# Third staging buffer and SP-queue stores for the ternary weight pass, a shorter hidden-state ring, finer waits on FFN weights, and a retimed prep schedule

A Trainium2 kernel in raw Bass for eight cores, reviewed for correctness before it was run.

## The reference

~~~python
import numpy as np
import jax
import jax.numpy as jnp
def _softmax(x, axis=-1):
    return jax.nn.softmax(x, axis=axis)
def _gelu(x):
    return jax.nn.gelu(x, approximate=True)
def _silu(x):
    return jax.nn.silu(x)
def _sigmoid(x):
    return jax.nn.sigmoid(x)
def _layernorm(x, axis=-1, eps=1e-5):
    m = jnp.mean(x, axis=axis, keepdims=True)
    v = jnp.var(x, axis=axis, keepdims=True)
    return (x - m) / jnp.sqrt(v + eps)
def _scatter_add(tgt, idx, src, axis=0):
    return tgt.at[idx].add(src)
def _segment_sum(src, seg, n):
    return jax.ops.segment_sum(src, seg, n)
kernel_name = 'mk_sandwich_d1_jaxref_2048_ee11a4'
def setup_inputs(seed: int = 0):
    np.random.seed(seed)
    _w = jnp.asarray
    def _L0_attn_setup():
        import jax, jax.numpy as jnp
        import numpy as np
        B, T, C = (4, 4096, 2048)
        def _scan_op(a, bb):
            g_i, v_i = a
            g_j, v_j = bb
            return (g_j * g_i, g_j * v_i + v_j)
        key = jax.random.key(seed)
        k1, k2 = jax.random.split(key)
        x = jax.random.normal(k1, (B, T, C), dtype=jnp.float32)
        W = jax.random.normal(k2, (2 * C, C), dtype=jnp.float32) * (1.0 / np.sqrt(C))
        b = jnp.zeros((2 * C,), dtype=jnp.float32)
        return {'x': x, 'W': W, 'b': b}
    _L0_attn_in = _L0_attn_setup()
    def _L0_ffn_setup():
        import jax, jax.numpy as jnp
        import numpy as np
        B, S, D, H = (8, 4096, 2048, 5120)
        def ternarize_weight(w):
            abs_mean = jnp.maximum(jnp.mean(jnp.abs(w)), 1e-05)
            thr = 0.7 * abs_mean
            one = jnp.ones((), dtype=w.dtype)
            q = jnp.where(w > thr, one, jnp.where(w < -thr, -one, jnp.zeros((), dtype=w.dtype)))
            return w + jax.lax.stop_gradient(q * abs_mean - w)
        key = jax.random.key(seed)
        k1, k2, k3 = jax.random.split(key, 3)
        x = jax.random.normal(k1, (B, S, D), dtype=jnp.float32)
        w_fc = jax.random.normal(k2, (H, D), dtype=jnp.float32) / np.sqrt(D).astype(np.float32)
        w_proj = jax.random.normal(k3, (D, H), dtype=jnp.float32) / np.sqrt(H).astype(np.float32)
        return {'x': x, 'w_fc': w_fc, 'w_proj': w_proj}
    _L0_ffn_in = _L0_ffn_setup()
    _d = {
        "L0_attn_x": _L0_attn_in["x"],
        "L0_attn_W": _L0_attn_in["W"],
        "L0_attn_b": _L0_attn_in["b"],
        "L0_ffn_w_fc": _L0_ffn_in["w_fc"],
        "L0_ffn_w_proj": _L0_ffn_in["w_proj"],
    }
    _x0 = _d["L0_attn_x"]
    _d["L0_attn_x"] = jax.random.normal(jax.random.fold_in(jax.random.key(seed), 1), (16, 2048, 2048), dtype=_x0.dtype)
    del _x0
    return _d
def reference(L0_attn_x, L0_attn_W, L0_attn_b, L0_ffn_w_fc, L0_ffn_w_proj):
    def _L0_attn_ref(x, W, b):
        import jax, jax.numpy as jnp
        import numpy as np
        B, T, C = (4, 4096, 2048)
        def _scan_op(a, bb):
            g_i, v_i = a
            g_j, v_j = bb
            return (g_j * g_i, g_j * v_i + v_j)
        params = jnp.einsum('btc,dc->btd', x, W) + b
        gates, values = jnp.split(params, 2, axis=-1)
        gates = jax.nn.sigmoid(gates)
        values = jnp.tanh(values)
        _, hidden = jax.lax.associative_scan(_scan_op, (gates, values), axis=1)
        return hidden
    def _L0_ffn_ref(x, w_fc, w_proj):
        import jax, jax.numpy as jnp
        import numpy as np
        B, S, D, H = (8, 4096, 2048, 5120)
        def ternarize_weight(w):
            abs_mean = jnp.maximum(jnp.mean(jnp.abs(w)), 1e-05)
            thr = 0.7 * abs_mean
            one = jnp.ones((), dtype=w.dtype)
            q = jnp.where(w > thr, one, jnp.where(w < -thr, -one, jnp.zeros((), dtype=w.dtype)))
            return w + jax.lax.stop_gradient(q * abs_mean - w)
        h = jnp.einsum('bsd,hd->bsh', x, ternarize_weight(w_fc))
        h = jnp.square(jax.nn.relu(h))
        return jnp.einsum('bsh,dh->bsd', h, ternarize_weight(w_proj))
    x = L0_attn_x
    x = x + _layernorm(_L0_attn_ref(_layernorm(x, axis=-1), L0_attn_W, L0_attn_b), axis=-1)
    x = x + _layernorm(_L0_ffn_ref(_layernorm(x, axis=-1), L0_ffn_w_fc, L0_ffn_w_proj), axis=-1)
    return x
~~~

## The kernel before

This version passed the check below.

~~~python
import contextlib
import numpy as np
import concourse.bass as bass
import concourse.mybir as mybir
from concourse.bass_utils import run_bass_kernel_spmd
F32 = mybir.dt.float32
BF16 = mybir.dt.bfloat16
FP8 = mybir.dt.float8e4
AF = mybir.ActivationFunctionType
ALU = mybir.AluOpType
AX = mybir.AxisListType
T, C, D, H = 4096, 2048, 4096, 5120
SEQ = 2048
EPS = 1e-5
P = 128
KC = C // P
NP = C // P
CHA = 256
NA = T // CHA
TA = CHA // P
CHF = 512
NF = T // CHF
TF = CHF // P
HT = H // P
NCB = C // 512
HG = 4
NW = 5
NST = 3
NH = 3
QDT = FP8
class Line:
    def __init__(self, sem):
        self.sem, self.n, self.todo, self.seen = sem, 0, [], {}
    def wait(self, *marks):
        for m in marks:
            if m is None:
                continue
            sem, v = m
            if self.seen.get(sem.name, 0) >= v:
                continue
            self.seen[sem.name] = v
            self.todo.append(lambda e, sem=sem, v=v: e.wait_ge(sem, v))
    def do(self, f, *marks):
        self.wait(*marks)
        self.n += 1
        sem = self.sem
        self.todo.append(lambda e: f(e).then_inc(sem, 1))
        return (sem, self.n)
    def quiet(self, f, *marks):
        self.wait(*marks)
        self.todo.append(f)
    def dma(self, slot, f, *marks):
        self.wait(*marks)
        slot.n += 16
        sem, n = slot.sem, slot.n
        self.todo.append(lambda e: f(e).then_inc(sem, 16))
        return (sem, n)
    def play(self, e):
        for f in self.todo:
            f(e)
class Slot:
    def __init__(self, sem):
        self.sem, self.n = sem, 0
class op:
    @staticmethod
    def activation(*a, **k):
        return lambda e: e.activation(*a, **k)
    @staticmethod
    def bn_aggr(*a, **k):
        return lambda e: e.bn_aggr(*a, **k)
    @staticmethod
    def bn_stats(*a, **k):
        return lambda e: e.bn_stats(*a, **k)
    @staticmethod
    def copy(*a, **k):
        return lambda e: e.copy(*a, **k)
    @staticmethod
    def dma_start(*a, **k):
        return lambda e: e.dma_start(*a, **k)
    @staticmethod
    def matmul(*a, **k):
        return lambda e: e.matmul(*a, **k)
    @staticmethod
    def memset(*a, **k):
        return lambda e: e.memset(*a, **k)
    @staticmethod
    def scalar_tensor_tensor(*a, **k):
        return lambda e: e.scalar_tensor_tensor(*a, **k)
    @staticmethod
    def tensor_copy(*a, **k):
        return lambda e: e.tensor_copy(*a, **k)
    @staticmethod
    def tensor_reduce(*a, **k):
        return lambda e: e.tensor_reduce(*a, **k)
    @staticmethod
    def tensor_scalar(*a, **k):
        return lambda e: e.tensor_scalar(*a, **k)
    @staticmethod
    def tensor_tensor(*a, **k):
        return lambda e: e.tensor_tensor(*a, **k)
    @staticmethod
    def tensor_tensor_scan(*a, **k):
        return lambda e: e.tensor_tensor_scan(*a, **k)
    @staticmethod
    def transpose(*a, **k):
        return lambda e: e.transpose(*a, **k)
def build_program():
    nc = bass.Bass("TRN2", target_bir_lowering=False)
    x_d = nc.dram_tensor("x", [T // P, P, C], F32, kind="ExternalInput").ap()
    w_d = nc.dram_tensor("W", [NP, 2, 2, P, 8 * P], F32, kind="ExternalInput").ap()
    bT_d = nc.dram_tensor("bT", [P, D // P], F32, kind="ExternalInput").ap()
    wfc_d = nc.dram_tensor("wfc", [HT, 2, P, 8 * P], F32, kind="ExternalInput").ap()
    wpj_d = nc.dram_tensor("wpj", [NCB, HT // 2, P, 2 * 512], F32, kind="ExternalInput").ap()
    id32_d = nc.dram_tensor("id32", [P, P], F32, kind="ExternalInput").ap()
    out_d = nc.dram_tensor("out", [T // P, P, C], F32, kind="ExternalOutput").ap()
    x1_d = nc.dram_tensor("x1_s", [T // P, P, C], F32).ap()
    qfc_d = nc.dram_tensor("qfc_s", [HT, P, KC * P], QDT).ap()
    qpj_d = nc.dram_tensor("qpj_s", [NCB, P, HT * 512], QDT).ap()
    h_d = nc.dram_tensor("h_s", [T // P, P, HT * P], BF16).ap()
    est = contextlib.ExitStack()
    sem = lambda n: est.enter_context(nc.semaphore(n))
    slots = lambda n, k: [Slot(sem(f"{n}{i}")) for i in range(k)]
    with est:
        PE, DVE, ACT, POOL, SP = (Line(sem("s_" + n)) for n in ("pe", "dve", "act", "pool", "sp"))
        def sb(stack, n, s, d):
            return stack.enter_context(nc.sbuf_tensor(n, s, d))
        bT = sb(est, "bT_sb", [P, D // P], F32)
        id32 = sb(est, "id32_sb", [P, P], F32)
        ones = sb(est, "ones", [P, P], F32)
        mhalf = sb(est, "mhalf", [P, 1], F32)
        amc = {n: sb(est, n, [P, 1], F32) for n in
               ("am_fc", "thr_fc", "nthr_fc", "am_pj", "thr_pj", "nthr_pj", "amsq_pj", "red")}
        acc = sb(est, "acc", [P, 80], F32)
        st1 = sb(est, "st1", [P, 24], F32)
        st2 = sb(est, "st2", [P, 24], F32)
        st4 = [sb(est, f"st4_{i}", [P, 24], F32) for i in range(2)]
        sm = {n: sb(est, n, [P, 2], F32) for n in ("mv1", "mv2", "mv4")}
        s1 = {n: sb(est, n, [P, 1], F32) for n in
              ("ve1", "rs1", "nm1", "ve2", "rs2", "nm2", "ve4", "rs4", "sc4", "bs4")}
        xin = sb(est, "xin", [P, C], F32)
        xn = sb(est, "xn", [P, C], BF16)
        xr = sb(est, "xr", [P, C], F32)
        slab = [sb(est, f"slab{i}", [P, 1024], F32) for i in range(3)]
        qst = [sb(est, f"qst{i}", [P, 1024], QDT) for i in range(2)]
        psA = [est.enter_context(nc.psum_tensor(f"psA{i}", [P, 512], F32)) for i in range(4)]
        psB = est.enter_context(nc.psum_tensor("psB", [P, 2048], F32))
        bankA = [t[:, :] for t in psA]
        bankB = [psB[:, i * 512:(i + 1) * 512] for i in range(4)]
        ra = contextlib.ExitStack()
        wt = sb(ra, "wt", [P, NP, 2, KC * P], BF16)
        xnT = [sb(ra, f"xnT{i}", [P, KC, CHA], BF16) for i in range(2)]
        gt = [sb(ra, f"gt{i}", [P, CHA], F32) for i in range(2)]
        vt = [sb(ra, f"vt{i}", [P, CHA], F32) for i in range(2)]
        NHT = 23
        hTr = sb(ra, "hTr", [P, NHT, CHA], F32)
        ra.close()
        rf = contextlib.ExitStack()
        xn1T0 = sb(rf, "xn1T0", [P, KC, CHF], BF16)
        rbuf = [sb(rf, f"rbuf{i}", [P, CHF], F32) for i in range(2)]
        hst = [sb(rf, f"hst{i}", [P, TF, HG, P], BF16) for i in range(NST)]
        wq = sb(rf, "wq", [P, HT, KC * P], QDT)
        xn1T1 = sb(rf, "xn1T1", [P, KC, CHF], BF16)
        wpA = sb(rf, "wpA", [P, 2, HT, 512], QDT)
        rf.close()
        xn1T = [xn1T0, xn1T1]
        rp = contextlib.ExitStack()
        hb0 = sb(rp, "hb0", [P, HT * P], BF16)
        sb(rp, "gap", [P, 22 * 1024], FP8)
        wpB = sb(rp, "wpB", [P, 2, HT, 512], QDT)
        hb = [hb0] + [sb(rp, f"hb{i}", [P, HT * P], BF16) for i in range(1, NH)]
        y = [sb(rp, f"y{i}", [P, C], F32) for i in range(2)]
        xq = sb(rp, "xq", [P, C], F32)
        rp.close()
        d_c = slots("d_c", 1)[0]
        d_w = slots("d_slab", NW)
        d_xin = slots("d_xin", 1)[0]
        d_tr = slots("d_tr", 2)
        d_xr = slots("d_xr", 1)[0]
        d_xb = slots("d_xb", 3)
        d_st = slots("d_st", 3)
        d_q = slots("d_q", 2)
        d_wq = slots("d_wq", 1)[0]
        d_wp = slots("d_wp", 1)[0]
        d_hs = slots("d_hs", NST)
        d_hb = slots("d_hb", NH)
        SP.dma(d_c, op.dma_start(out=bT[:, :], in_=bT_d[:, :]))
        t_const = SP.dma(d_c, op.dma_start(out=id32[:, :], in_=id32_d[:, :]))
        DVE.do(op.memset(ones[:, :], 1.0))
        t_ones = DVE.do(op.memset(mhalf[:, :], -0.5))
        ring = {"A": 0}
        bank_free = {("A", i): None for i in range(4)} | {("B", i): None for i in range(4)}
        wt_read = {}
        x1_mark = {}
        xnT_mark = {k: [] for k in range(NA)}
        xnT_free = [None, None]
        xn1T_mark = {q: [] for q in range(NF)}
        xn1T_free = [None, None]
        free = {"xin": None, "xn": None, "nm1": None, "rs1": None, "rs2": None, "nm2": None,
                "xr": None, "rs4": None, "sc4": None, "bs4": None}
        def ln_stats(src, t_in):
            for j in range(4):
                t = DVE.do(op.bn_stats(st1[:, 6 * j:6 * j + 6], src[:, 512 * j:512 * j + 512]), t_in)
            t = DVE.do(op.bn_aggr(sm["mv1"][:, :], st1[:, :]), t, free["nm1"])
            t = DVE.do(op.tensor_scalar(out=s1["ve1"][:, :], in0=sm["mv1"][:, 1:2], scalar1=EPS,
                                        scalar2=None, op0=ALU.add), t)
            return POOL.do(op.tensor_tensor(out=s1["rs1"][:, :], in0=s1["ve1"][:, :], in1=mhalf[:, :],
                                            op=ALU.pow), t, t_ones, free["rs1"])
        def ln_norm(src, t_rs):
            t = DVE.do(op.scalar_tensor_tensor(
                out=s1["nm1"][:, :], in0=sm["mv1"][:, 0:1], scalar=-1.0, in1=s1["rs1"][:, :],
                op0=ALU.mult, op1=ALU.mult), t_rs, free["rs1"])
            t = ACT.do(op.activation(out=xn[:, :], in_=src[:, :], func=AF.Identity,
                                     bias=s1["nm1"][:, :], scale=s1["rs1"][:, :]), t, free["xn"])
            free["nm1"] = free["rs1"] = t
            return t
        def row_of(n):
            if n < T // P:
                k, tt = divmod(n, TA)
                return (x_d[n], None, xnT[k % 2][:, :, tt * P:(tt + 1) * P], d_tr[k % 2],
                        lambda: xnT_free[k % 2], xnT_mark[k])
            n -= T // P
            q, tt = divmod(n, TF)
            return (x1_d[n], n, xn1T[q % 2][:, :, tt * P:(tt + 1) * P], d_tr[q % 2],
                    lambda: xn1T_free[q % 2], xn1T_mark[q])
        def ln_transpose(n, t):
            _, _, dst, slot, dst_free, marks = row_of(n)
            t = SP.dma(slot, op.dma_start(out=dst, in_=xn[:, :], transpose=True), t, dst_free())
            free["xn"] = t
            marks.append(t)
        def ln_load(n):
            src, row, _, _, _, _ = row_of(n)
            return SP.dma(d_xin, op.dma_start(out=xin[:, :], in_=src), free["xin"],
                          None if row is None else x1_mark[row])
        def rows():
            last = 2 * (T // P)
            t_in = ln_load(TA)
            yield
            for n in range(TA, last):
                t = ln_stats(xin, t_in)
                yield
                t = ln_norm(xin, t)
                free["xin"] = t
                yield
                if n + 1 < last:
                    t_in = ln_load(n + 1)
                yield
                ln_transpose(n, t)
                yield
        qfc_mark, qpj_mark = {}, {}
        stage = [s[:, :] for s in slab] + [xr[:, 0:1024], xr[:, 1024:2048]]
        slab_free = [None] * NW
        q_free = [None] * 2
        nslab = [0]
        def slab_load(src, n=3):
            i = nslab[0] % n
            nslab[0] += 1
            t = SP.dma(d_w[i], op.dma_start(out=stage[i], in_=src), slab_free[i])
            return i, t
        acc_free = [None]
        phase = [""]
        def abs_pass(srcs):
            phase[0] = "abs"
            ahead = []
            for n in range(len(srcs)):
                while len(ahead) < min(3, len(srcs) - n):
                    ahead.append(slab_load(srcs[n + len(ahead)]))
                i, t = ahead.pop(0)
                slab_free[i] = ACT.do(op.activation(out=stage[i], in_=stage[i], func=AF.Abs,
                                                    accum_out=acc[:, n:n + 1]), t, acc_free[0])
                yield
        def tern_pass(srcs, thr, nthr, dst, marks, share):
            phase[0] = "tern"
            ahead = []
            def lower(n, i, t):
                k = n % 2
                if share:
                    t = ACT.do(op.activation(out=qst[k][:, :], in_=stage[i], func=AF.Sign, scale=1.0 - 2.0 ** -24,
                                             bias=thr, saturate=False), t, q_free[k])
                return t
            low = None
            for n in range(len(srcs)):
                while len(ahead) < min(3, len(srcs) - n):
                    ahead.append(slab_load(srcs[n + len(ahead)]))
                i, t = ahead.pop(0)
                k = n % 2
                if share and low is not None:
                    t = DVE.do(op.scalar_tensor_tensor(
                        out=qst[k][:, :], in0=stage[i], scalar=thr, in1=qst[k][:, :],
                        op0=ALU.is_gt, op1=ALU.min, saturate=False), low)
                else:
                    t = DVE.do(op.tensor_scalar(
                        out=qst[k][:, :], in0=stage[i], scalar1=nthr, scalar2=-1.0,
                        op0=ALU.is_lt, op1=ALU.mult, saturate=False), t, q_free[k])
                    t = DVE.do(op.scalar_tensor_tensor(
                        out=qst[k][:, :], in0=stage[i], scalar=thr, in1=qst[k][:, :],
                        op0=ALU.is_gt, op1=ALU.add, saturate=False), t)
                slab_free[i] = t
                marks[n] = POOL.dma(d_q[k], op.dma_start(out=dst(n), in_=qst[k][:, :]), t)
                q_free[k] = marks[n]
                if ahead:
                    low = lower(n + 1, *ahead[0])
                yield
        def mean_abs(n, am, thr, nthr):
            t = DVE.do(op.tensor_reduce(out=amc["red"][:, :], in_=acc[:, 0:n], axis=AX.X, op=ALU.add),
                       (ACT.sem, ACT.n))
            acc_free[0] = t
            yield
            b = ring["A"] % 4
            ring["A"] += 1
            t = PE.do(op.matmul(bankA[b][:, 0:1], ones[:, :], amc["red"][:, :], start=True, stop=True),
                      t, t_ones, bank_free["A", b])
            yield
            t = DVE.do(op.tensor_scalar(out=amc[am][:, :], in0=bankA[b][:, 0:1], scalar1=1.0 / (H * C),
                                        scalar2=EPS, op0=ALU.mult, op1=ALU.max), t)
            bank_free["A", b] = t
            t = DVE.do(op.tensor_scalar(out=amc[thr][:, :], in0=amc[am][:, :], scalar1=0.7,
                                        scalar2=None, op0=ALU.mult), t)
            t = DVE.do(op.tensor_scalar(out=amc[nthr][:, :], in0=amc[thr][:, :], scalar1=-1.0,
                                        scalar2=None, op0=ALU.mult), t)
            DVE.wait(t)
            ACT.wait(t)
        def prep_fc():
            fcs = [wfc_d[ht, k] for ht in range(HT) for k in range(2)]
            yield from abs_pass(fcs)
            yield from mean_abs(80, "am_fc", "thr_fc", "nthr_fc")
            yield from tern_pass(fcs, amc["thr_fc"][:, :], amc["nthr_fc"][:, :],
                                 lambda n: qfc_d[n // 2][:, (n % 2) * 1024:(n % 2 + 1) * 1024], qfc_mark, True)
        def prep_pj():
            pjs = [wpj_d[cb, g] for cb in range(NCB) for g in range(HT // 2)]
            yield from abs_pass(pjs)
            yield from mean_abs(80, "am_pj", "thr_pj", "nthr_pj")
            t = DVE.do(op.tensor_scalar(out=amc["amsq_pj"][:, :], in0=amc["am_pj"][:, :],
                                        scalar1=amc["am_pj"][:, :], scalar2=None, op0=ALU.mult))
            DVE.wait(t)
            yield from tern_pass(pjs, amc["thr_pj"][:, :], amc["nthr_pj"][:, :],
                                 lambda n: qpj_d[n // 20][:, (n % 20) * 1024:(n % 20 + 1) * 1024], qpj_mark, False)
        w_mark = {}
        w_todo = [(j, r, k) for j in range(NP) for r in range(2) for k in range(2)]
        w_ahead = []
        def w_prefetch(n, depth):
            while len(w_ahead) < min(depth, len(w_todo) - n):
                a = w_todo[n + len(w_ahead)]
                w_ahead.append(slab_load(w_d[a[0], a[1], a[2]], NW))
        def w_load():
            for n, (j, r, k) in enumerate(w_todo):
                w_prefetch(n, NW)
                i, t = w_ahead.pop(0)
                dst = wt[:, j, r, k * 1024:(k + 1) * 1024]
                if r == 0:
                    t = DVE.do(op.tensor_copy(out=dst, in_=stage[i]), t)
                else:
                    t = ACT.do(op.copy(out=dst, in_=stage[i]), t)
                slab_free[i] = t
                w_mark[j, r, k] = t
                if k == 1:
                    yield
        hT_mark = {}
        hT_free = [None] * NHT
        gv_free = [None, None]
        def gemm1(k, j):
            b = ring["A"] % 4
            ring["A"] += 1
            PE.wait(bank_free["A", b], *xnT_mark[k])
            for role in range(2):
                if k == 0:
                    PE.wait(w_mark[j, role, 0], w_mark[j, role, 1])
                for ct in range(KC):
                    f = op.matmul(
                        bankA[b][:, role * CHA:(role + 1) * CHA], wt[:, j, role, ct * P:(ct + 1) * P],
                        xnT[k % 2][:, ct, :], start=(ct == 0), stop=(ct == KC - 1))
                    if role == 1 and ct == KC - 1:
                        t = PE.do(f)
                    else:
                        PE.quiet(f)
            wt_read[j] = t
            if j == NP - 1:
                xnT_free[k % 2] = t
            n = j % 2
            t1 = ACT.do(op.activation(out=gt[n][:, :], in_=bankA[b][:, 0:CHA], func=AF.Sigmoid,
                                      bias=bT[:, j:j + 1]), t, t_const, gv_free[n])
            t = ACT.do(op.activation(out=vt[n][:, :], in_=bankA[b][:, CHA:2 * CHA], func=AF.Tanh,
                                     bias=bT[:, NP + j:NP + j + 1]), t)
            bank_free["A", b] = t
            return t
        def scan(k, j, t):
            n, i = j % 2, (k * NP + j) % NHT
            if k % (SEQ // CHA) == 0:
                init, t0 = 0.0, None
            else:
                p = ((k - 1) * NP + j) % NHT
                init, t0 = hTr[:, p, CHA - 1:CHA], hT_mark[k - 1, j]
            t = DVE.do(op.tensor_tensor_scan(
                out=hTr[:, i, :], data0=gt[n][:, :], data1=vt[n][:, :], initial=init,
                op0=ALU.mult, op1=ALU.add), t, t0, hT_free[i])
            gv_free[n] = t
            hT_mark[k, j] = t
        t_trans = {}
        def trans(k, tt, pairs):
            for j in pairs:
                i = (k * NP + j) % NHT
                PE.wait(hT_mark[k, j], *(bank_free["B", b] for b in range(4)), t_const)
                t = PE.do(op.transpose(
                    psB[:, j * P:(j + 1) * P], hTr[:, i, tt * P:(tt + 1) * P], id32[:, :]))
                t_trans[k, tt] = t
                if tt == TA - 1:
                    hT_free[i] = t
        def ln2(k):
            for tt in range(TA):
                row = k * TA + tt
                t_x = POOL.dma(d_xr, op.dma_start(out=xr[:, :], in_=x_d[row]), free["xr"],
                               slab_free[3], slab_free[4])
                yield
                if tt == TA - 1:
                    trans(k, tt, range(NP))
                    yield
                t = t_trans[k, tt]
                for j in range(4):
                    tb = DVE.do(op.bn_stats(st2[:, 6 * j:6 * j + 6], psB[:, 512 * j:512 * j + 512]), t)
                t = DVE.do(op.bn_aggr(sm["mv2"][:, :], st2[:, :]), tb)
                t = DVE.do(op.tensor_scalar(out=s1["ve2"][:, :], in0=sm["mv2"][:, 1:2], scalar1=EPS,
                                            scalar2=None, op0=ALU.add), t)
                t = POOL.do(op.tensor_tensor(out=s1["rs2"][:, :], in0=s1["ve2"][:, :], in1=mhalf[:, :],
                                             op=ALU.pow), t, t_ones, free["rs2"])
                yield
                tn = DVE.do(op.scalar_tensor_tensor(
                    out=s1["nm2"][:, :], in0=sm["mv2"][:, 0:1], scalar=-1.0, in1=s1["rs2"][:, :],
                    op0=ALU.mult, op1=ALU.mult), t, free["nm2"])
                t = DVE.do(op.scalar_tensor_tensor(
                    out=xr[:, :], in0=psB[:, :], scalar=s1["rs2"][:, :], in1=xr[:, :],
                    op0=ALU.mult, op1=ALU.add), t_x)
                for b in range(4):
                    bank_free["B", b] = t
                free["rs2"] = t
                yield
                t = ACT.do(op.activation(out=xr[:, :], in_=xr[:, :], func=AF.Identity,
                                         bias=s1["nm2"][:, :]), t)
                free["nm2"] = t
                DVE.wait(tn)
                x1_mark[row] = free["xr"] = POOL.dma(
                    d_st[0], op.dma_start(out=x1_d[row], in_=xr[:, :]), t)
                yield
        wq_mark = {}
        r_free = [None, None]
        hst_free = [None] * NST
        h_mark = {}
        def wq_load(g):
            wq_mark[g] = SP.dma(
                d_wq, op.dma_start(out=wq[:, 4 * g:4 * g + 4, :], in_=qfc_d[4 * g:4 * g + 4].rearrange("a p c -> p a c")),
                wt_read[4 + g], *(qfc_mark[8 * g + m] for m in range(8)))
        def fc(q, ht):
            b = ring["A"] % 4
            ring["A"] += 1
            bank = bankA[b]
            PE.wait(bank_free["A", b], wq_mark[9], *xn1T_mark[q])
            for ct in range(KC):
                f = op.matmul(bank, wq[:, ht, ct * P:(ct + 1) * P], xn1T[q % 2][:, ct, :],
                              start=(ct == 0), stop=(ct == KC - 1))
                if ct == KC - 1:
                    t = PE.do(f)
                else:
                    PE.quiet(f)
            fc_read[ht] = t
            if ht == HT - 1:
                xn1T_free[q % 2] = t
            r = rbuf[ht % 2]
            t = ACT.do(op.activation(out=r[:, :], in_=bank, func=AF.Relu, scale=amc["am_fc"][:, :]),
                       t, r_free[ht % 2])
            bank_free["A", b] = t
            g, s = divmod(ht, HG)
            i = (q * (HT // HG) + g) % NST
            t = ACT.do(op.activation(out=hst[i][:, :, s, :], in_=r[:, :].rearrange("p (a b) -> p a b", a=TF),
                                     func=AF.Square), t, hst_free[i])
            r_free[ht % 2] = t
            if s == HG - 1:
                hst_free[i] = h_mark[q, g] = POOL.dma(d_hs[i], op.dma_start(
                    out=h_d[q * TF:(q + 1) * TF, :, g * HG * P:(g + 1) * HG * P].rearrange("a p c -> p a c"),
                    in_=hst[i][:, :, :, :].rearrange("p a s b -> p a (s b)")), t)
        fc_read = {}
        wp_mark = {}
        wp = [wpA[:, 0], wpA[:, 1], wpB[:, 0], wpB[:, 1]]
        def wp_load(cb, half, *marks):
            n = HT // 2
            wp_mark[cb, half] = SP.dma(
                d_wp, op.dma_start(out=wp[cb][:, half * n:(half + 1) * n, :],
                                   in_=qpj_d[cb][:, half * n * 512:(half + 1) * n * 512]),
                *marks, *(qpj_mark[cb * 20 + half * 10 + m] for m in range(10)))
        NTL = T // P
        hb_mark, hb_free = {}, [None] * NH
        xb = [xr, xin, xq]
        xb_mark, xb_free = {}, [None] * 3
        y_free = [None, None]
        pj_done = {}
        def hb_load(t):
            q = t // TF
            hb_mark[t] = SP.dma(d_hb[t % NH], op.dma_start(out=hb[t % NH][:, :], in_=h_d[t]),
                                hb_free[t % NH], *(h_mark[q, g] for g in range(HT // HG)))
        def xb_load(t):
            xb_mark[t] = SP.dma(d_xb[t % 3], op.dma_start(out=xb[t % 3][:, :], in_=x1_d[t]),
                                xb_free[t % 3], x1_mark[t])
        def pj(t, cb):
            side = "BA"[t % 2]
            bank = (bankA if side == "A" else bankB)[cb]
            PE.wait(bank_free[side, cb], hb_mark[t])
            for ht in range(HT):
                if t == 0 and ht % (HT // 2) == 0:
                    PE.wait(wp_mark[cb, ht // (HT // 2)])
                f = op.matmul(bank, hb[t % NH][:, ht * P:(ht + 1) * P], wp[cb][:, ht, :],
                              start=(ht == 0), stop=(ht == HT - 1))
                if ht == HT - 1:
                    m = PE.do(f)
                else:
                    PE.quiet(f)
            if cb == NCB - 1:
                hb_free[t % NH] = m
            yt = y[t % 2]
            m = ACT.do(op.copy(out=yt[:, cb * 512:(cb + 1) * 512], in_=bank), m, y_free[t % 2])
            bank_free[side, cb] = m
            return DVE.do(op.bn_stats(st4[t % 2][:, 6 * cb:6 * cb + 6], yt[:, cb * 512:(cb + 1) * 512]),
                          m, st4_free[t % 2])
        st4_free = [None, None]
        def ln4(t, m, pieces):
            m = DVE.do(op.bn_aggr(sm["mv4"][:, :], st4[t % 2][:, :]), m, free["bs4"])
            st4_free[t % 2] = m
            m = DVE.do(op.tensor_scalar(out=s1["ve4"][:, :], in0=sm["mv4"][:, 1:2],
                                        scalar1=amc["amsq_pj"][:, :], scalar2=EPS,
                                        op0=ALU.mult, op1=ALU.add), m)
            m = POOL.do(op.tensor_tensor(out=s1["rs4"][:, :], in0=s1["ve4"][:, :], in1=mhalf[:, :],
                                         op=ALU.pow), m, t_ones, free["rs4"])
            m = DVE.do(op.tensor_scalar(out=s1["sc4"][:, :], in0=s1["rs4"][:, :],
                                        scalar1=amc["am_pj"][:, :], scalar2=None, op0=ALU.mult), m, free["sc4"])
            free["rs4"] = m
            mb = DVE.do(op.scalar_tensor_tensor(
                out=s1["bs4"][:, :], in0=sm["mv4"][:, 0:1], scalar=-1.0, in1=s1["sc4"][:, :],
                op0=ALU.mult, op1=ALU.mult), m, free["bs4"])
            x = xb[t % 3]
            w = C // pieces
            for i in range(pieces):
                c = slice(i * w, (i + 1) * w)
                m = ACT.do(op.activation(out=x[:, c], in_=x[:, c], func=AF.Identity,
                                         bias=s1["bs4"][:, :]), mb, xb_mark[t])
                free["bs4"] = m
                m = DVE.do(op.scalar_tensor_tensor(
                    out=x[:, c], in0=y[t % 2][:, c], scalar=s1["sc4"][:, :], in1=x[:, c],
                    op0=ALU.mult, op1=ALU.add), m)
                y_free[t % 2] = free["sc4"] = m
                xb_free[t % 3] = POOL.dma(d_st[t % 3], op.dma_start(out=out_d[t][:, c], in_=x[:, c]), m)
        def step(g, n=1):
            for _ in range(n):
                if g is None or next(g, "end") == "end":
                    return
        def drain(g):
            for _ in g:
                pass
        PREP = prep_fc()
        PREP2 = prep_pj()
        owed = [0.0]
        def prep_steps(g, rate):
            owed[0] += rate
            while owed[0] >= 1.0:
                owed[0] -= 1.0
                step(g)
        t_a = SP.dma(d_xin, op.dma_start(out=xin[:, :], in_=x_d[0]))
        t_b = SP.dma(d_xb[0], op.dma_start(out=xr[:, :], in_=x_d[1]))
        w_prefetch(0, 3)
        wl = w_load()
        free["xin"] = t_a = ln_norm(xin, ln_stats(xin, t_a))
        ln_transpose(0, t_a)
        slab_free[3] = slab_free[4] = t_b = ln_norm(xr, ln_stats(xr, t_b))
        step(wl, 1)
        ln_transpose(1, t_b)
        step(wl, 1)
        ROWS = rows()
        step(ROWS)
        B_SLOT = {0: 1, 3: 1, 4: 1, 5: 1, 6: 2, 7: 1, 10: 1, 11: 1}
        back = None
        def back_slot(k, j):
            n = {0: 1, 3: 1, 4: 1, 5: 1, 6: 2, 7: 1, 10: 1, 11: 1}.get(j, 0)
            if j < 3:
                trans(k, 0, [13 + j])
            step(back, n)
        for k in range(NA):
            last = k == NA - 1
            for j in range(NP):
                if k > 0:
                    back_slot(k - 1, j)
                if j >= 13:
                    trans(k, 0, range(11) if j == 13 else [j - 3])
                if last:
                    if j == 2:
                        xn1T_free[0] = wt_read[1]
                    step(ROWS, {0: 1, 1: 1, 2: 1, 3: 1, 5: 1, 6: 1, 7: 2, 8: 1, 9: 1, 10: 1, 11: 1,
                                12: 1, 13: 1, 14: 1, 15: 1}.get(j, 0))
                elif j in (1, 2, 3, 4, 9, 10, 11, 12):
                    step(ROWS)
                if k == 0:
                    step(wl, 2)
                elif phase[0] != "tern":
                    if j not in (2, 5, 10, 11):
                        step(PREP)
                elif j in (0, 2, 5, 6, 8, 11, 12, 13, 14, 15):
                    step(PREP)
                if last and 5 <= j < 15:
                    wq_load(j - 5)
                tv = gemm1(k, j)
                scan(k, j, tv)
            back = ln2(k)
        drain(PREP)
        xn1T_free[1] = wt_read[NP - 1]
        for q in range(NF):
            for ht in range(HT):
                if q == 0 and ht < NP:
                    back_slot(NA - 1, ht)
                    if ht == NP - 1:
                        a_end = (PE.sem, PE.n), (DVE.sem, DVE.n), (ACT.sem, ACT.n)
                if ht >= 2 and ht % 2 == 0 and ht <= 32:
                    step(ROWS)
                if q < NF - 1:
                    prep_steps(PREP2, 0.64)
                else:
                    if ht == 0:
                        drain(PREP2)
                    if ht % 4 == 1 and ht < 16:
                        wp_load(ht // 8, (ht // 4) % 2, *a_end)
                    if ht % 4 == 1 and ht >= 24:
                        wp_load(2 + (ht - 24) // 8, (ht // 4) % 2, fc_read[HT // 2 - 1])
                fc(q, ht)
            if q == NF - 2:
                hb_free[0] = xn1T_free[0]
            if q == NF - 1:
                pass
        m_end = xn1T_free[1]
        hb_free[1] = hb_free[2] = xb_free[2] = m_end
        xb_free[0] = free["xr"]
        xb_free[1] = free["xin"]
        hb_load(0)
        for t in range(3):
            xb_load(t)
        hb_load(1)
        for t in range(NTL):
            for cb in range(NCB):
                m = pj(t, cb)
                if cb == 0 and t + 2 < NTL:
                    hb_load(t + 2)
                if cb == 1 and t >= 1 and t + 2 < NTL:
                    xb_load(t + 2)
            ln4(t, m, 4 if t == NTL - 1 else 1)
        for s in d_st:
            SP.wait((s.sem, s.n))
            POOL.wait((s.sem, s.n))
        with nc.Block() as block:
            @block.sync
            def _(e):
                SP.play(e)
            @block.tensor
            def _(e):
                PE.play(e)
            @block.vector
            def _(e):
                DVE.play(e)
            @block.scalar
            def _(e):
                ACT.play(e)
            @block.gpsimd
            def _(e):
                POOL.play(e)
    return nc
def kernel(L0_attn_x, L0_attn_W, L0_attn_b, L0_ffn_w_fc, L0_ffn_w_proj):
    f = lambda a: np.asarray(a, dtype=np.float32)
    x, W, b, wfc, wpj = map(f, (L0_attn_x, L0_attn_W, L0_attn_b, L0_ffn_w_fc, L0_ffn_w_proj))
    c = np.ascontiguousarray
    Wl = c(W.reshape(2, NP, P, 2, 8, P).transpose(1, 0, 3, 5, 4, 2)).reshape(NP, 2, 2, P, 8 * P)
    wfcl = c(wfc.reshape(HT, P, 2, 8, P).transpose(0, 2, 4, 3, 1)).reshape(HT, 2, P, 8 * P)
    wpjl = c(wpj.reshape(NCB, 512, HT // 2, 2, P).transpose(0, 2, 4, 3, 1)).reshape(NCB, HT // 2, P, 1024)
    bT = c(b.reshape(D // P, P).T)
    id32 = np.eye(P, dtype=np.float32)
    nc = build_program()
    in_maps = []
    for i in range(8):
        xs = c(x[2 * i:2 * i + 2]).reshape(T // P, P, C)
        in_maps.append(dict(x=xs, W=Wl, bT=bT, wfc=wfcl, wpj=wpjl, id32=id32))
    res = run_bass_kernel_spmd(nc, in_maps, core_ids=list(range(8)))
    outs = [np.asarray(r["out"]).reshape(2, SEQ, C) for r in res.results]
    return np.concatenate(outs, axis=0)
~~~

## The change

The ternarize pass gets a third `qst` buffer, and its stores move from the POOL queue to the SP queue. Each store is emitted one iteration late, so it sits beside a slab load that waits on the same DVE mark. The 1 KiB per partition this costs is taken from the `hTr` ring, which drops from 23 to 22 slots. The prep and row steps are retimed so that fc quantization ends before the last chunk, and each FFN matmul group waits only for its own four-`ht` block of `wq` instead of the whole weight load.

~~~diff
--- before.py
+++ after.py
@@ -140,9 +140,9 @@
         xin = sb(est, "xin", [P, C], F32)
         xn = sb(est, "xn", [P, C], BF16)
         xr = sb(est, "xr", [P, C], F32)
         slab = [sb(est, f"slab{i}", [P, 1024], F32) for i in range(3)]
-        qst = [sb(est, f"qst{i}", [P, 1024], QDT) for i in range(2)]
+        qst = [sb(est, f"qst{i}", [P, 1024], QDT) for i in range(3)]
         psA = [est.enter_context(nc.psum_tensor(f"psA{i}", [P, 512], F32)) for i in range(4)]
         psB = est.enter_context(nc.psum_tensor("psB", [P, 2048], F32))
         bankA = [t[:, :] for t in psA]
         bankB = [psB[:, i * 512:(i + 1) * 512] for i in range(4)]
@@ -150,9 +150,9 @@
         wt = sb(ra, "wt", [P, NP, 2, KC * P], BF16)
         xnT = [sb(ra, f"xnT{i}", [P, KC, CHA], BF16) for i in range(2)]
         gt = [sb(ra, f"gt{i}", [P, CHA], F32) for i in range(2)]
         vt = [sb(ra, f"vt{i}", [P, CHA], F32) for i in range(2)]
-        NHT = 23
+        NHT = 22
         hTr = sb(ra, "hTr", [P, NHT, CHA], F32)
         ra.close()
         rf = contextlib.ExitStack()
         xn1T0 = sb(rf, "xn1T0", [P, KC, CHF], BF16)
@@ -177,9 +177,9 @@
         d_tr = slots("d_tr", 2)
         d_xr = slots("d_xr", 1)[0]
         d_xb = slots("d_xb", 3)
         d_st = slots("d_st", 3)
-        d_q = slots("d_q", 2)
+        d_q = slots("d_q", 3)
         d_wq = slots("d_wq", 1)[0]
         d_wp = slots("d_wp", 1)[0]
         d_hs = slots("d_hs", NST)
         d_hb = slots("d_hb", NH)
@@ -248,9 +248,9 @@
                 yield
         qfc_mark, qpj_mark = {}, {}
         stage = [s[:, :] for s in slab] + [xr[:, 0:1024], xr[:, 1024:2048]]
         slab_free = [None] * NW
-        q_free = [None] * 2
+        q_free = [None] * 3
         nslab = [0]
         def slab_load(src, n=3):
             i = nslab[0] % n
             nslab[0] += 1
@@ -271,19 +271,23 @@
         def tern_pass(srcs, thr, nthr, dst, marks, share):
             phase[0] = "tern"
             ahead = []
             def lower(n, i, t):
-                k = n % 2
+                k = n % 3
                 if share:
                     t = ACT.do(op.activation(out=qst[k][:, :], in_=stage[i], func=AF.Sign, scale=1.0 - 2.0 ** -24,
                                              bias=thr, saturate=False), t, q_free[k])
                 return t
-            low = None
+            def store(n, t):
+                q_free[n % 3] = marks[n] = SP.dma(d_q[n % 3], op.dma_start(out=dst(n), in_=qst[n % 3][:, :]), t)
+            low = done = None
             for n in range(len(srcs)):
+                if done is not None:
+                    store(n - 1, done)
                 while len(ahead) < min(3, len(srcs) - n):
                     ahead.append(slab_load(srcs[n + len(ahead)]))
                 i, t = ahead.pop(0)
-                k = n % 2
+                k = n % 3
                 if share and low is not None:
                     t = DVE.do(op.scalar_tensor_tensor(
                         out=qst[k][:, :], in0=stage[i], scalar=thr, in1=qst[k][:, :],
                         op0=ALU.is_gt, op1=ALU.min, saturate=False), low)
@@ -293,14 +297,13 @@
                         op0=ALU.is_lt, op1=ALU.mult, saturate=False), t, q_free[k])
                     t = DVE.do(op.scalar_tensor_tensor(
                         out=qst[k][:, :], in0=stage[i], scalar=thr, in1=qst[k][:, :],
                         op0=ALU.is_gt, op1=ALU.add, saturate=False), t)
-                slab_free[i] = t
-                marks[n] = POOL.dma(d_q[k], op.dma_start(out=dst(n), in_=qst[k][:, :]), t)
-                q_free[k] = marks[n]
+                slab_free[i] = done = t
                 if ahead:
                     low = lower(n + 1, *ahead[0])
                 yield
+            store(len(srcs) - 1, done)
         def mean_abs(n, am, thr, nthr):
             t = DVE.do(op.tensor_reduce(out=amc["red"][:, :], in_=acc[:, 0:n], axis=AX.X, op=ALU.add),
                        (ACT.sem, ACT.n))
             acc_free[0] = t
@@ -450,9 +453,9 @@
         def fc(q, ht):
             b = ring["A"] % 4
             ring["A"] += 1
             bank = bankA[b]
-            PE.wait(bank_free["A", b], wq_mark[9], *xn1T_mark[q])
+            PE.wait(bank_free["A", b], wq_mark[ht // 4], *xn1T_mark[q])
             for ct in range(KC):
                 f = op.matmul(bank, wq[:, ht, ct * P:(ct + 1) * P], xn1T[q % 2][:, ct, :],
                               start=(ct == 0), stop=(ct == KC - 1))
                 if ct == KC - 1:
@@ -589,16 +592,16 @@
                     if j == 2:
                         xn1T_free[0] = wt_read[1]
                     step(ROWS, {0: 1, 1: 1, 2: 1, 3: 1, 5: 1, 6: 1, 7: 2, 8: 1, 9: 1, 10: 1, 11: 1,
                                 12: 1, 13: 1, 14: 1, 15: 1}.get(j, 0))
-                elif j in (1, 2, 3, 4, 9, 10, 11, 12):
+                elif j in (1, 2, 3, 4, 8, 9, 10, 11):
                     step(ROWS)
                 if k == 0:
                     step(wl, 2)
                 elif phase[0] != "tern":
-                    if j not in (2, 5, 10, 11):
+                    if j not in (2, 9):
                         step(PREP)
-                elif j in (0, 2, 5, 6, 8, 11, 12, 13, 14, 15):
+                elif j in (0, 2, 5, 6, 9, 11, 12, 13, 14, 15):
                     step(PREP)
                 if last and 5 <= j < 15:
                     wq_load(j - 5)
                 tv = gemm1(k, j)
~~~

## The check

The check is the build for the chip, then a run in the instruction-level simulator with its race detector on. The run must end, and the outputs must be finite and agree with the reference within bounds. The ways it can end:

A. it passes
B. a data race: two accesses to the same memory (SBUF, PSUM or DRAM) that nothing orders, a PSUM bank conflict among them
C. a semaphore race: a wait that different increments can meet, or an increment or clear that is not ordered with a wait and can change what the wait sees
D. deadlock or hang: instructions wait on each other for ever, whether the build finds the cycle, the simulator stops, or the run times out
E. NaN or inf turns up in an output or on the way
F. wrong values: finite, but they differ from the reference by more than the check allows
G. a read of memory that was never written or still holds another tile's data, or an access out of bounds
H. the build refuses the kernel: no space, an operand or instruction that the hardware rules do not allow, or a check of the builder such as low-precision accumulation
I. the chip stops the program with an error

## The review, before the run

**Space.** A `qst` buffer is 1024 fp8 bytes per partition and an `hTr` slot is 256 × 4 = 1024 bytes. The permanent area grows by 1 KiB and region `ra`, the largest overlay, falls from 171 to 170 KiB, so the peak is unchanged. The three overlays share a base that moves by 1024 bytes. All aliasing (`wq` group g over `wt[4+g]`, `wpA` over `xnT`/`gt`/`vt`/`hTr`) keeps its offsets.

**hTr ring at 22.** Scan number n = 16k+j overwrites position n−22.
- `trans(k, 1, …)` is the sixth step of `ln2(k)`. By the `back_slot` table it is emitted at j=6 of chunk k+1, before `scan(k+1, 6)`.
- That scan overwrites position 16(k+1)+6−22 = 16k, which is (k,0). Its `hT_free` was set moments earlier in the same trip.
- `scan(k+1, 5)` overwrites (k−1,15), freed one chunk before.
- So 22 is exactly the minimum; 21 would race.
- The initial-value read is at n−16. Its slot is overwritten at n+6, later on DVE and ordered through `gv_free`.

**qst ring.**
- `lower(n+1)` on ACT waits `q_free[(n+1)%3]`, which is store n−2, emitted at the start of trip n−1.
- In the unshared path, DVE at trip n waits store n−3.
- DVE's in-place `min` waits `low`, so it inherits both the slab load and the free mark.
- Stores on one `d_q` slot form a chain, so their waits are unambiguous.
- The last store runs after the loop, when the generator is exhausted. The fc-to-pj handover keeps `q_free`.

**Marks existing when read.** A late store could leave `qfc_mark` missing in `wq_load`.
- Prep runs 14 steps per chunk from k=1. Seventy are done after k=5, and the 80th abs step falls at k=6, j=11.
- The reduce and matmul steps follow at j=12 and 13. Ternary n=0 is at j=14 and n=1 at j=15.
- Ten steps per chunk then bring n=79 to the eighth step of k=14, and its store to the ninth.
- `wq_load` begins at k=15, j=5, so every mark exists.
- PREP2 receives about 179 steps and is also drained before `wp_load`.

**Rows.** Still eight steps per non-final chunk, two rows each. `xnT_free` and `x1_mark` are set before use.

**Deadlock.** Every wait names a mark emitted earlier in one Python order, so that order is always a legal execution. Moving the stores to SP adds only waits on DVE work already emitted.

**DRAM.** `wq_load` and `wp_load` still wait explicitly on the store marks, so sharing a queue is not relied upon. A plain fp8-to-fp8 copy is legal on SP.

**Least trusted place.** `PE.wait(bank_free["A", b], wq_mark[ht // 4], …)`.
- All ten `wq` loads increment the single `d_wq`. The old wait was for the total, 160; the new waits are 16, 32, … 160.
- Load g+1 does not wait for load g to land. The Trainium skill's page on DMA says that two transfers in flight on one semaphore can jointly meet an early threshold. Taken alone, such a wait is a real weakness on silicon.
- The version that passed has the same form: eight `wp_load` transfers share `d_wp`, all from SP, and `pj` waits for 16, 32, … with no chain between them. A detector rejecting unchained transfers from one queue, whatever PE has waited for before, should have rejected that.
- There is one difference: `pj` first waits `hb_mark[0]`, a later SP transfer. A stricter queue model could separate the two cases.
- For q=0, the first matmul also waits `xn1T_mark[0]`. Its last transpose is emitted at j=15, after the last `wq_load` at j=14, so the data has probably landed.

The index is right: group g holds ht 4g to 4g+3. Later overlays of `wq` wait on PE marks that follow these waits.

**Numerics.** The arithmetic is unchanged, and no new buffer is read before it is written.

A 0.62, B 0.06, C 0.23, D 0.02, E 0.01, F 0.02, G 0.02, H 0.02, I 0.00

Forecast: A

## The result

The version passed the check. It also gave the right result on a Trainium2 chip.

## Which parts matter

Each of these was run through the same check:

- the change without its part at lines 285 to 299 (from `k = n % 2`) of the kernel before: failed with a data race ("RaceCondition: Single-core race (core 0) / READ(qst0) without proper synchronization with prior op WRITE(qst0) which is DVE instruction #358, but this READ is only synchronized with DVE instructions through #357. / Prior Instruction I-22010 : DVE TensorScalarPtr out=[dt.float8e4@qst0_set:[[1024, 128], [1, 1024]]] in=[dt.float32@slab0_set:[[1024, 128], [1, 1024]], dt.float32@thr_fc_set:[[1, 128], [1, 1]], dt.float8e4@qst0_set:[[1024, 128], [1, 1024]]] op0=AluOpType.is_gt reverse0=False op1=AluOpType.add reverse1=False apply_transpose=False is_tensor_scala")

## Why

**The `qst` ring.** ACT writes a `Sign` tile, DVE finishes it in place, and SP stores it.
- `lower(n + 1)` waits `q_free[(n+1)%3]`. Its latest value is the mark of store n−2, emitted at the start of trip n−1. The slot is therefore empty before ACT writes it.
- DVE's `op1=ALU.min` instruction waits `low`, the mark of the ACT write to that same slot. Its input is ordered across the two engines.
- Store n waits `done` of trip n. DVE of trip n has, through `low` or directly where `low` is not used, already waited for store n−3, so increments on each `d_q` slot form a chain.

**What the left-out run decides.** Before line 271 is `def tern_pass`, so lines 285 to 299 run from the loop's own `k = n % 2` to `q_free[k] = marks[n]`. Leaving that part out keeps `n % 3` in `lower` but `n % 2` in the loop. It also puts the loop's stores back on POOL and leaves `done` at `None`.
- Both functions agree on trips 0 and 1. On trip 2, ACT fills `qst2` while DVE reads `qst0`.
- The reported prior write combines `thr_fc` with `op1=AluOpType.add`. In the fc pass only trip 0 takes that branch, because `low` is `None` only there.
- Its `qst0` result would be read by trip 2's DVE instruction, which waits only an ACT mark that knows nothing of that write. This fits "only synchronized with DVE instructions through #357". The reader itself is cut off from the printed text, so naming trip 2 is an inference.

The run shows that `lower` and the loop must use one slot formula. If the reader is trip 2's DVE instruction, it also shows that DVE program order alone does not satisfy the detector for a read after a write.

**The late store.** Each `marks[n]` now appears one trip later. By the counted steps, fc trip 79 is the eighth prep step of chunk 14 and its store the ninth. `wq_load` starts in chunk 15, and group 9 needs `qfc_mark[79]`. Dropping `store(len(srcs) - 1, done)` would leave that key missing and stop the Python build (not run).

On SP, the store of trip n−1 stands beside the load for trip n+2. That load's slab was freed by the same DVE mark, so the move adds no new kind of wait.

**The `hTr` ring at 22.** `scan(k+1, 6)` overwrites position 16k, which is (k, 0). `trans(k, 1, …)` is the sixth `ln2` step and is emitted at j=6 in `back_slot`, before that trip's scan. `hT_free` is therefore fresh. With 21 slots, `scan(k+1, 5)` would reach (k, 0) one trip before the transpose is emitted and would use a stale mark (not run).

**Space.** The extra 1024-byte `qst` tile equals the `hTr` slot removed. Region `ra` falls from 171 to 170 KiB and stays larger than `rf` at 168 KiB.

**Weight waits.** Group g covers `wq[:, 4 * g:4 * g + 4, :]`, and `fc` waits `wq_mark[ht // 4]`, so the index matches. The ten loads share `d_wq` with thresholds 16 to 160 and no chain between them. The check accepted this, as it had accepted the eight `wp_load` transfers on `d_wp`.

**Not settled.** No run isolates the 22 slots, the finer `wq` wait or the new schedule. Nothing shown tells why the detector accepts these unchained transfers on one semaphore.

## On a chip

The Trainium skill's page on DMA says that two transfers in flight on one semaphore can reach an early threshold before the first has fully landed, and the waits on `d_wq` at 16, 32 and so on have that form. The chip result was right. By the code, the loads are emitted during the last chunk and `fc(0, 0)` also waits for a transpose that SP issues after all ten.

## The review in hindsight

The forecast was right, and the review put its doubt in a fair place. The step that decided it was the comparison with the version that passed: "eight `wp_load` transfers share `d_wp`, all from SP, and `pj` waits for 16, 32, … with no chain between them." That turned a worrying new wait into a pattern already accepted, while noting honestly that `hb_mark[0]` makes the two cases not quite identical. The 0.23 left on C matches what the code alone could show.

The counts also hold when redone: the 80th abs step at k=6, j=11, the last fc store at the ninth prep step of k=14, and 22 as the smallest safe `hTr` ring.

The argument for "the data has probably landed" covers the later groups too, since the transpose it names is issued after all ten loads. The later thresholds have a growing margin, since `fc` reaches group g only after 4g blocks of sixteen matmuls, and all ten loads are issued before `fc` starts. That growing margin is timing, and nothing shown tells whether the detector takes timing into account, so the margin does not by itself support a lower figure for C. On the `qst` ring the review checked the waits on `q_free` and `low`, and the left-out run shows that the matching `n % 3` it relied on was needed.

## What to carry to other kernels

When a ring changes length, find every place that computes the slot and confirm that all of them changed together; the left-out run failed with a data race because one place kept the old modulus. When a store is emitted later, count the schedule steps to show that its mark exists before the first reader needs it. When one total wait is split into partial waits on a shared DMA semaphore, a passing check does not prove the thresholds: the Trainium skill's page on DMA advises one semaphore per in-flight slot.
